# A change to a kernel

A Trainium2 kernel in raw Bass. Each change is traced through the code before it is run; then its result is given, and at the end why.

## The inputs

From the reference program:

~~~python
kernel_name = 'mk_flamingo_gated_d2_seqx_r4_698d0b'
~~~

The reference program's inputs, by name, type and shape:

~~~text
x: float32 [32, 112, 256]
ctx_768: float32 [32, 375, 192]
g_xattn: float32 [2]
g_ffn: float32 [2]
L0_xattn_Wq: float32 [256, 256]
L0_xattn_Wk: float32 [256, 192]
L0_xattn_Wv: float32 [256, 192]
L0_xattn_Wo: float32 [256, 256]
L0_xattn_bo: float32 [256]
L0_ffn_W: float32 [256, 256]
L0_ffn_b: float32 [256]
L0_ffn_lora_down: float32 [4, 100]
L0_ffn_lora_up: float32 [50, 4]
L0_ffn_down_aux: float32 [100, 256]
L0_ffn_up_aux: float32 [256, 50]
L1_xattn_Wq: float32 [256, 256]
L1_xattn_bq: float32 [256]
L1_xattn_Wk: float32 [192, 256]
L1_xattn_bk: float32 [256]
L1_xattn_Wv: float32 [192, 256]
L1_xattn_bv: float32 [256]
L1_ffn_W_qkv: float32 [256, 768]
L1_ffn_b_qkv: float32 [768]
L1_ffn_W_gate: float32 [256, 8]
L1_ffn_b_gate: float32 [8]
L1_ffn_W_experts: float32 [8, 256, 256]
L1_ffn_b_experts: float32 [8, 256]
~~~

## The kernel

This version passes the check below. Parts that the changes do not touch are left out, as marked.

~~~python
import math
from contextlib import ExitStack
import concourse.bass as bass
from concourse import mybir
F32 = mybir.dt.float32
F16 = mybir.dt.float16
U32 = mybir.dt.uint32
ALU = mybir.AluOpType
ACT = mybir.ActivationFunctionType
AX = mybir.AxisListType
P = 128
SX = 16.0
SW = 256.0
SM = 1024.0
STAGES = 5
SHIFT2 = math.log(16) * 4 * SX ** 2
EPS = 1e-5
DMA = 16
PEEL = 5
class Chain:
    def __init__(self, sem, steps, by=1):
        self.sem, self.steps, self.by = sem, steps.split(), by
    def after(self, step, b):
        return b * (self.by * len(self.steps)) + self.by * (self.steps.index(step) + 1)
def past(b):
    return not (isinstance(b, int) and b < 0)
def flamingo_kernel(nc, x, ctx_T, ctx_n, consts, consts16, k_init, gates, bias_rows, w_lin, lora_downT, down_aux, lora_upT, up_auxT,
                    w_l1v, w_l1qT, w_l1kT, b_l1q, w_qk, w_vg, b_stack, w_exp, b_exp, out):
    NB, LQ, D = x.shape
    _, LKP, NKC, DN = ctx_n.shape
    LK = LKP * NKC
    KD = D // P
    H0, HD0 = 4, D // 4
    H1, HD1 = 16, D // 16
    E = w_exp.shape[2]
    NG = 4
    with ExitStack() as ctx:
        def sb(name, shape, dt=F32):
            return ctx.enter_context(nc.sbuf_tensor(name, shape, dt))
        def pair(name, shape):
            return sb(name + "_hi", shape, F16), sb(name + "_lo", shape, F16)
        def chain(name, steps, by=1):
            return Chain(ctx.enter_context(nc.semaphore(name)), steps, by)
        def sem(name):
            return ctx.enter_context(nc.semaphore(name))
        quad = ctx.enter_context(nc.psum_tensor("quad", [P, 4, 512], F32))
        bankD, bankC, bankB, bankE = (ctx.enter_context(nc.psum_tensor(f"bank{n}", [P, 512], F32)) for n in "DCBE")
# ... lines 48 to 62 left out
        WQ, WK, WV, WO, WF = range(5)
# ... lines 64 to 68 left out
        RANK, UDIM = lora_upT.shape[0], up_auxT.shape[0]
# ... lines 70 to 74 left out
        NQK, NVG = 2 * D, D + E
        wqk, wvg = sb("wqk", [P, KD, NQK]), sb("wvg", [P, KD, NVG])
        wqk_hi, wqk_lo = pair("wqks", [P, KD, NQK])
        wvg_hi, wvg_lo = pair("wvgs", [P, KD, NVG])
        NST = DN + NQK + NVG
        stack_f = sb("stack_f", [2, NST])
        stack_h = sb("stack_h", [2, NST], F16)
        stack = sb("stack", [P, NST], F16)
        b_A = stack[:, 0:DN]
        b_qk = stack[:, DN:DN + NQK]
        b_vg = stack[:, DN + NQK:NST]
        wex = sb("wex", [P, KD, E, D])
        wex_hi, wex_lo = pair("wexs", [P, KD, E, D])
        bex = sb("bex", [P, D])
        bex16 = sb("bex16", [P, D], F16)
        ctf = sb("ctf", [P, KD, LK])
        kvA, kvB = sb("kvA", [P, 3, LK], F16), sb("kvB", [P, 3, LK], F16)
        kc0 = sb("kc0", [P, 2, LK], F16)
        kcA, kcB, kcm = (sb(n, [P, LK], F16) for n in ("kcA", "kcB", "kcm"))
        ctn = sb("ctn", [LKP, NKC, DN])
        k_hi, k_lo = pair("k", [P, KD, LK])
        v0 = sb("v0", [LKP, NKC, H0, HD0 + 1])
        xin, xg = sb("xin", [LQ, D]), sb("xg", [LQ, D])
        x1, x1g = sb("x1", [LQ, D]), sb("x1g", [LQ, D])
        x2, x2g = sb("x2", [LQ, D]), sb("x2g", [LQ, D])
        x3, acc, xout = sb("x3", [LQ, D]), sb("acc", [LQ, D]), sb("xout", [LQ, D])
        ln_st = [sb(f"ln{n}_st", [LQ, 6]) for n in range(4)]
        ln_mv = [sb(f"ln{n}_mv", [LQ, 2]) for n in range(4)]
        ln_ve = [sb(f"ln{n}_ve", [LQ, 1]) for n in range(4)]
        ln_rs = [sb(f"ln{n}_rs", [LQ, 1]) for n in range(4)]
        xn = [sb(f"xn{n}", [LQ, D]) for n in range(4)]
        xT = [pair(f"xT{n}", [P, KD, LQ]) for n in range(4)]
        q_hi, q_lo = pair("q", [P, KD, LQ])
        mx0, m0h = sb("mx0", [LQ, P]), sb("m0h", [P, LQ], F16)
        p0T = sb("p0T", [LKP, 2, NKC, 2, LQ])
        rec0, o0 = sb("rec0", [LQ, H0]), sb("o0", [LQ, D])
        oT_hi, oT_lo = pair("oT", [P, KD, LQ])
        qp_hi, qp_lo = pair("qp", [P, KD, LQ])
        mx1, m1h = sb("mx1", [LQ, 1]), sb("m1h", [P, LQ], F16)
        p1T = sb("p1T", [LKP, NKC, LQ])
        z = sb("z", [P, KD, LQ])
# ... lines 116 to 130 left out
        prep, prep_pe, prep_act, prep_pool = sem("prep_dve"), sem("prep_pe"), sem("prep_act"), sem("prep_pool")
        ct_in, cn_in, x_in = chain("ct_in", "c", DMA), chain("cn_in", "c", DMA), chain("x_in", "x", DMA)
# ... lines 133 to 135 left out
        ctT = [chain(f"ctT{n}", "hi lo") for n in range(2)]
        kps = chain("kps", "ps hi lo")
        vps = chain("vps", "ps copy")
# ... lines 139 to 168 left out
        def at(i):
            return [i - s if 0 <= i - s < NB else None for s in range(STAGES)]
        def iterations(eng, body):
            for i in range(PEEL):
                body(*at(i))
            with eng.Fori(PEEL, NB) as i:
                body(i, i - 1, i - 2, i - 3, i - 4)
            for i in range(NB, NB + STAGES - 1):
                body(*at(i))
        @block.sync
        def _(sp):
# ... lines 180 to 185 left out
            def load_ctx_T(b):
                if past(b - 1):
                    sp.wait_ge(ctT[0].sem, ctT[0].after("lo", b - 1))
                    sp.wait_ge(ctT[1].sem, ctT[1].after("lo", b - 1))
                sp.dma_start(ctf[:], ctx_T[b]).then_inc(ct_in.sem, DMA)
            def load_ctx_n(c):
                if past(c - 1):
                    sp.wait_ge(zs.sem, zs.after("ps", c - 1))
                sp.dma_start(ctn[:], ctx_n[c]).then_inc(cn_in.sem, DMA)
            def load_x(b):
                if past(b - 1):
                    sp.wait_ge(xg_s.sem, xg_s.after("sum", b - 1))
                    sp.wait_ge(ln[0].sem, ln[0].after("xn", b - 1))
                sp.dma_start(xin[:], x[b]).then_inc(x_in.sem, DMA)
            def copy_B_to_C(b):
                sp.wait_ge(copyAB.sem, copyAB.after("c", b))
                if past(b - 1):
                    sp.wait_ge(st1.sem, st1.after("ps", b - 1))
                sp.dma_start(kc0[:], kvB[:, 0:2, :]).then_inc(copyBC.sem, DMA)
                sp.dma_start(kcA[0:64, :], kvB[0:64, 2, :]).then_inc(copyBC.sem, DMA)
                sp.dma_start(kcA[64:P - 1, :], kvB[65:P, 2, :]).then_inc(copyBC.sem, DMA)
                sp.dma_start(kcB[0:64, :], kvB[0:64, 2, :]).then_inc(copyBC.sem, DMA)
                sp.dma_start(kcm[32:33, :], kvB[64:65, 2, :]).then_inc(copyBC.sem, DMA)
            def copy_A_to_B(a):
                sp.wait_ge(ctT[0].sem, ctT[0].after("lo", a))
                sp.wait_ge(ctT[1].sem, ctT[1].after("lo", a))
                if past(a - 1):
                    sp.wait_ge(copyBC.sem, copyBC.after("m", a - 1))
                sp.dma_start(kvB[:], kvA[:]).then_inc(copyAB.sem, DMA)
            def store(d):
                sp.wait_ge(fin.sem, fin.after("sum", d))
                sp.dma_start(out[d], xout[:]).then_inc(stored.sem, DMA)
# ... lines 218 to 228 left out
            def body(a, b, c, d, e, more):
                A, B, C, DD, EE = (v is not None for v in (a, b, c, d, e))
                if A: load_x(a)
                if C: load_ctx_n(c)
                if A and more: load_ctx_T(a + 1)
                if B: copy_B_to_C(b)
                if A: copy_A_to_B(a)
                if EE: store(e)
# ... lines 237 to 245 left out
        def _(pe):
            mm = pe.matmul
            def group(o, terms):
                for n, (w, m) in enumerate(terms):
                    last = mm(o, w, m, start=(n == 0), stop=(n == len(terms) - 1))
                return last
            def three(wh, wl, mh, ml):
                return [(wh, mh), (wh, ml), (wl, mh)]
# ... lines 254 to 265 left out
            pe.wait_ge(prep, PREP)
            pe.wait_ge(prep_pool, POOL_PREP)
            pe.wait_ge(loads[0], 7 * DMA)
            def kv_terms(w, cols, keys, stationary_w):
                wh, wl = lin_hi[:, w, :, cols], lin_lo[:, w, :, cols]
                xh, xl, xs = kvA[:, 0, keys], kvA[:, 1, keys], kvA[:, 2, keys]
                terms = [(wh[:, 0], xh), (wh[:, 0], xl), (wl[:, 0], xh), (wh[:, 1], xs), (wl[:, 1], xs)]
                return terms if stationary_w else [(m, w) for w, m in terms]
            def project_k(a):
                pe.wait_ge(ctT[0].sem, ctT[0].after("lo", a))
                pe.wait_ge(ctT[1].sem, ctT[1].after("lo", a))
                if past(a - 1):
                    pe.wait_ge(st0[0].sem, st0[0].after("exp", a - 1))
                for m in range(KD):
                    last = group(quad[:, m, 0:LK], kv_terms(WK, slice(m * P, (m + 1) * P), slice(0, LK), True))
                last.then_inc(kps.sem, 1)
            def project_v(a):
                if past(a - 1):
                    pe.wait_ge(st0[1].sem, st0[1].after("exp", a - 1))
                for c in range(NKC):
                    last = group(quad[0:LKP, 2 + c // 2, c % 2 * D:(c % 2 + 1) * D],
                                 kv_terms(WV, slice(0, D), slice(c * LKP, (c + 1) * LKP), False))
                last.then_inc(vps.sem, 1)
            def norm_T(n, b, bank, free, step, fb):
                pe.wait_ge(ln[n].sem, ln[n].after("xn", b))
                if past(fb):
                    pe.wait_ge(free.sem, free.after(step, fb))
                for c in range(KD):
                    last = pe.transpose(bank[:, c * LQ:(c + 1) * LQ], xn[n][:, c * P:(c + 1) * P], ident[0:LQ, 0:LQ])
                last.then_inc(xTs[n].sem, 1)
            def project_q(b):
                pe.wait_ge(xTs[0].sem, xTs[0].after("lo", b))
                h, l = xT[0]
                for m in range(KD):
                    cols = slice(m * P, (m + 1) * P)
                    last = group(bankB[:, m * LQ:(m + 1) * LQ], [t for c in range(KD) for t in three(
                        lin_hi[:, WQ, c, cols], lin_lo[:, WQ, c, cols], h[:, c, :], l[:, c, :])])
                last.then_inc(qs.sem, 1)
            def scores0(b):
                pe.wait_ge(qs.sem, qs.after("hi", b))
                pe.wait_ge(kps.sem, kps.after("lo", b))
                pe.wait_ge(vps.sem, vps.after("copy", b))
                if past(b - 3):
                    pe.wait_ge(st2[1].sem, st2[1].after("exp", b - 3))
                for h in range(H0):
                    r, c = slice(h % 2 * HD0, h % 2 * HD0 + HD0), h // 2
                    last = mm(quad[0:LQ, h, 0:LK], q_hi[r, c, :], k_hi[r, c, :], start=True, stop=True)
                    if h % 2:
                        last.then_inc(sh0[h // 2].sem, 1)
            def max0_T(b):
                pe.wait_ge(sh0[0].sem, sh0[0].after("max", b))
                pe.wait_ge(sh0[1].sem, sh0[1].after("max", b))
                pe.wait_ge(qs.sem, qs.after("lo", b))
                pe.transpose(bankB[:, 0:LQ], mx0[:], ident[0:LQ, 0:LQ]).then_inc(mt0.sem, 1)
# ... lines 320 to 332 left out
            def values0(b):
                pe.wait_ge(st0[0].sem, st0[0].after("exp", b))
                pe.wait_ge(st0[1].sem, st0[1].after("exp", b))
                for h in range(H0):
                    last = group(bankB[0:LQ, h * (HD0 + 1):(h + 1) * (HD0 + 1)],
                                 [(p0T[:, h % 2, c, h // 2, :], v0[:, c, h, :]) for c in range(NKC)])
                last.then_inc(pv0.sem, 1)
            def out0_T(b):
                pe.wait_ge(pv0.sem, pv0.after("norm", b))
                for c in range(KD):
                    last = pe.transpose(bankB[:, c * LQ:(c + 1) * LQ], o0[:, c * P:(c + 1) * P], ident[0:LQ, 0:LQ])
                last.then_inc(ot_s.sem, 1)
            def project_o(b):
                pe.wait_ge(ot_s.sem, ot_s.after("lo", b))
                group(bankB[0:LQ, 0:D], [t for c in range(KD) for t in three(
                    oT_hi[:, c, :], oT_lo[:, c, :], lin_hi[:, WO, c, :], lin_lo[:, WO, c, :])]).then_inc(wo_s.sem, 1)
            def ffn0(c_):
                pe.wait_ge(xTs[1].sem, xTs[1].after("lo", c_))
                h, l = xT[1]
                group(bankB[0:LQ, 0:D], [t for c in range(KD) for t in three(
                    h[:, c, :], l[:, c, :], lin_hi[:, WF, c, :], lin_lo[:, WF, c, :])]).then_inc(f0_s.sem, 1)
            def query_keys(c_):
                pe.wait_ge(xTs[2].sem, xTs[2].after("lo", c_))
                h, l = xT[2]
                for m in range(KD):
                    cols = slice(m * P, (m + 1) * P)
                    last = group(bankC[:, m * LQ:(m + 1) * LQ], [t for c in range(KD) for t in three(
                        A_hi[:, c, cols], A_lo[:, c, cols], h[:, c, :], l[:, c, :])] + [(b_A[:, cols], ones16)])
                last.then_inc(qps.sem, 1)
            def scores1(c_):
                pe.wait_ge(qps.sem, qps.after("lo", c_))
                pe.wait_ge(copyBC.sem, copyBC.after("m", c_))
                group(bankC[0:LQ, 0:LK], [(qp_hi[:, 0, :], kc0[:, 0, :]), (qp_hi[:, 1, :], kcA[:])]).then_inc(sh1.sem, 1)
            def max1_T(c_):
                pe.wait_ge(sh1.sem, sh1.after("max", c_))
                pe.transpose(bankC[0:1, 0:LQ], mx1[:], ident[0:LQ, 0:LQ]).then_inc(mt1.sem, 1)
            def scores1_T(c_):
                pe.wait_ge(mt1.sem, mt1.after("copy", c_))
                for c in range(NKC):
                    keys = slice(c * LKP, (c + 1) * LKP)
                    last = group(bankC[0:LKP, c * LQ:(c + 1) * LQ], [
                        (kc0[:, 0, keys], qp_hi[:, 0, :]), (kc0[:, 0, keys], qp_lo[:, 0, :]), (kc0[:, 1, keys], qp_hi[:, 0, :]),
                        (kcA[:, keys], qp_hi[:, 1, :]), (kcB[:, keys], qp_lo[:, 1, :]), (kcm[:, keys], m1h[:])])
                last.then_inc(st1.sem, 1)
            def sums1(c_):
                pe.wait_ge(st1.sem, st1.after("exp", c_))
                pe.wait_ge(cn_in.sem, cn_in.after("c", c_))
                for m in range(KD):
                    last = group(bankC[:, m * LQ:(m + 1) * LQ],
                                 [(ctn[:, c, m * P:(m + 1) * P], p1T[:, c, :]) for c in range(NKC)])
                last.then_inc(zs.sem, 1)
            def out1(c_):
                pe.wait_ge(zs.sem, zs.after("copy", c_))
                group(bankC[0:LQ, 0:D + 1], [(z[:, c, :], wv1[:, c, :]) for c in range(KD)]).then_inc(o1_s.sem, 1)
            def project_qk(d):
                pe.wait_ge(xTs[3].sem, xTs[3].after("lo", d))
                h, l = xT[3]
                for m in range(4):
                    cols = slice(m * P, (m + 1) * P)
                    last = group(bankD[:, m * LQ:(m + 1) * LQ], [t for c in range(KD) for t in three(
                        wqk_hi[:, c, cols], wqk_lo[:, c, cols], h[:, c, :], l[:, c, :])] + [(b_qk[:, cols], ones16)])
                last.then_inc(qk_s.sem, 1)
            def project_vg(d):
                pe.wait_ge(xTs[3].sem, xTs[3].after("lo", d))
                if past(d - 1):
                    pe.wait_ge(moe[NG - 1].sem, moe[NG - 1].after("odd", d - 1))
                h, l = xT[3]
                group(bankE[0:LQ, 0:NVG], [t for c in range(KD) for t in three(
                    h[:, c, :], l[:, c, :], wvg_hi[:, c, :], wvg_lo[:, c, :])] + [(ones16, b_vg)]).then_inc(vg_s.sem, 1)
            def scores2(d, a, b):
                pe.wait_ge(qk_s.sem, qk_s.after("khi", d))
                if a is not None:
                    pe.wait_ge(kps.sem, kps.after("lo", a))
                    pe.wait_ge(vps.sem, vps.after("copy", a))
                elif b is not None:
                    pe.wait_ge(st0[0].sem, st0[0].after("exp", b))
# ... lines 409 to 417 left out
            def max2_T(d):
                pe.wait_ge(sh2.sem, sh2.after("max_b", d))
                pe.wait_ge(acc_s.sem, acc_s.after("sum", d))
                pe.transpose(bankD[:, 0:LQ], mx2[:], ident[0:LQ, 0:LQ]).then_inc(mt2.sem, 1)
# ... lines 422 to 435 left out
            def experts(j, d):
                if j == 0:
                    pe.wait_ge(vg_s.sem, vg_s.after("exp", d))
                else:
                    pe.wait_ge(moe[j - 1].sem, moe[j - 1].after("odd", d))
                h, l = xT[3]
                cols = slice(2 * j, 2 * j + 2)
                group(bankE[0:LQ, 0:2 * D], [t for c in range(KD) for t in three(
                    h[:, c, :], l[:, c, :], wex_hi[:, c, cols].rearrange("p e n -> p (e n)"),
                    wex_lo[:, c, cols].rearrange("p e n -> p (e n)"))]).then_inc(moe[j].sem, 1)
            def values2(d):
                pe.wait_ge(st2[0].sem, st2[0].after("lo", d))
                pe.wait_ge(st2[1].sem, st2[1].after("lo", d))
                pe.wait_ge(vg_s.sem, vg_s.after("lo", d))
                pe.wait_ge(mt2.sem, mt2.after("copy", d))
                for h in range(H1):
                    c, n, s = h // 8, h % 8 // 2, h % 2
                    last = group(bankD[:, h * (HD1 + 1):(h + 1) * (HD1 + 1)], three(
                        p2_hi[:, n, 2 * c + s, :], p2_lo[:, n, 2 * c + s, :], v2_hi[:, h, :], v2_lo[:, h, :]))
                last.then_inc(pv2.sem, 1)
            def combine_T(d):
                pe.wait_ge(gate_s.sem, gate_s.after("bias", d))
                pe.wait_ge(qk_s.sem, qk_s.after("klo", d))
                pe.transpose(bankD[:, 0:LQ], cgb[:], ident[0:LQ, 0:LQ]).then_inc(cT_s.sem, 1)
            def expert_bias(d):
                pe.wait_ge(cT_s.sem, cT_s.after("copy", d))
                mm(bankD[0:LQ, 0:D], cT[:], bex16[:], start=True, stop=True).then_inc(cb_s.sem, 1)
            def body(a, b, c, d, e):
                A, B, C, DD, EE = (v is not None for v in (a, b, c, d, e))
                if EE: values2(e)
                if B: norm_T(0, b, bankB, f0_s, "x2", b - 1)
                if DD: norm_T(3, d, bankD, pv2, "norm", d - 1)
                if B: project_q(b)
                if DD: project_qk(d)
                if B: scores0(b)
                if DD: project_vg(d)
                if C: norm_T(2, c, bankC, o1_s, "x3", c - 1)
                if DD: experts(0, d)
                if B: max0_T(b)
                if C: query_keys(c)
                if B: scores0_T(0, b)
                if B: scores0_T(1, b)
                if C: scores1(c)
                if DD: experts(1, d)
                if A: project_k(a)
                if C: max1_T(c)
                if DD: combine_T(d)
                if DD: expert_bias(d)
                if A: project_v(a)
                if C: scores1_T(c)
                if B: values0(b)
                if C: sums1(c)
                if B: out0_T(b)
                if DD: scores2(d, a, b)
                if DD: experts(2, d)
                if DD: max2_T(d)
                if C: out1(c)
                if DD: scores2_T(d)
                if B: project_o(b)
                if B: norm_T(1, b, bankB, wo_s, "x1", b)
                if B: ffn0(b)
                if DD: experts(3, d)
            iterations(pe, body)
        @block.scalar
        def _(act):
            act.wait_ge(loads[0], 7 * DMA)
            act.activation(th[:], gate_in[:], ACT.Tanh).then_inc(prep_act, 1)
            def hi(ch, step, b, dst, src, scale, free, fstep, fb):
                act.wait_ge(ch.sem, ch.after(step, b))
                if past(fb):
                    act.wait_ge(free.sem, free.after(fstep, fb))
                act.activation(dst, src, ACT.Copy, scale=scale).then_inc(ch.sem, 1)
            def cols(bank, k, w, rows=P):
                return bank[0:rows, 0:k * w].rearrange("p (k w) -> p k w", k=k)
            def keys_hi(a):
                hi(kps, "ps", a, k_hi[:], quad[:, 0:2, 0:LK], 1 / SW, st0[1], "ps", a - 1)
            def values_copy(a):
                hi(vps, "ps", a, v0[:].rearrange("p c h e -> p (c h) e")[:, :, 0:HD0],
                   quad[0:LKP, 2:4, :].rearrange("p n (w e) -> p (n w) e", e=HD0)[:, 0:NKC * H0, :], 1 / (SX * SW), pv0, "ps",
                   a - 1)
            def max0_copy(b):
                hi(mt0, "ps", b, m0h[:], bankB[:, 0:LQ], 1 / SM, st0[1], "ps", b - 1)
            def exp0(g, b):
                act.wait_ge(st0[g].sem, st0[g].after("ps", b))
                if past(b - 1):
                    act.wait_ge(pv0.sem, pv0.after("ps", b - 1))
                cs = (slice(0, 2), slice(2, 3))[g]
                w = (4, 2)[g] * LQ
                act.activation(p0T[:, :, cs].rearrange("p r c j q -> p r (c j q)"), quad[0:LKP, 2 * g:2 * g + 2, 0:w],
                               ACT.Exp, scale=HD0 ** -0.5 / SX ** 2).then_inc(st0[g].sem, 1)
            def out0_hi(b):
                hi(ot_s, "ps", b, oT_hi[:], cols(bankB, KD, LQ), SX, wo_s, "ps", b - 1)
            def qp_first(c):
                act.wait_ge(qps.sem, qps.after("ps", c))
                if past(c - 1):
                    act.wait_ge(st1.sem, st1.after("ps", c - 1))
                act.activation(m1h[32:33, :], bankC[0:1, LQ:2 * LQ], ACT.Copy, scale=1 / SW).then_inc(qps.sem, 1)
            def max1_copy(c):
                hi(mt1, "ps", c, m1h[0:1, :], bankC[0:1, 0:LQ], 1 / SM, st1, "ps", c - 1)
            def exp1(c):
                act.wait_ge(st1.sem, st1.after("ps", c))
                if past(c - 1):
                    act.wait_ge(zs.sem, zs.after("ps", c - 1))
                act.activation(p1T[:], cols(bankC, NKC, LQ, LKP), ACT.Exp, scale=SX ** -2).then_inc(st1.sem, 1)
            def sums1_copy(c):
                hi(zs, "ps", c, z[:], cols(bankC, KD, LQ), 1.0, o1_s, "ps", c - 1)
            def qk_hi(d):
                act.wait_ge(qk_s.sem, qk_s.after("ps", d))
                if past(d - 1):
                    act.wait_ge(st2[0].sem, st2[0].after("ps", d - 1))
                for s in range(2):
                    last = act.activation(q2_hi[:, :, s, :], cols(bankD, KD, LQ), ACT.Identity, scale=parity[:, s:s + 1])
                last.then_inc(qk_s.sem, 1)
                act.activation(k2_hi[:], bankD[:, 2 * LQ:4 * LQ].rearrange("p (k w) -> p k w", k=KD), ACT.Copy,
                               scale=1 / SW).then_inc(qk_s.sem, 1)
            def v2_copy(d):
                act.wait_ge(vg_s.sem, vg_s.after("ps", d))
                if past(d - 1):
                    act.wait_ge(pv2.sem, pv2.after("ps", d - 1))
                act.activation(v2_hi[:, :, 0:HD1], bankE[0:LQ, 0:D].rearrange("p (h e) -> p h e", h=H1), ACT.Copy,
                               scale=1 / SW).then_inc(vg_s.sem, 1)
            def gate_exp(d):
                act.wait_ge(vg_s.sem, vg_s.after("negmax", d))
                if past(d - 1):
                    act.wait_ge(gate_s.sem, gate_s.after("recip", d - 1))
                act.activation(eg[:], bankE[0:LQ, D:D + E], ACT.Exp, bias=ng[:], scale=1 / (SX * SW), accum_out=sg[:])\
                    .then_inc(vg_s.sem, 1)
            def max2_copy(d):
                hi(mt2, "ps", d, m2h[:], bankD[:, 0:LQ], 1 / SM, st2[0], "ps", d - 1)
            def exp2(g, d):
                act.wait_ge(st2[0].sem, st2[0].after("ps", d))
                if past(d - 1):
                    act.wait_ge(pv2.sem, pv2.after("ps", d - 1))
                ps = quad[0:LQ, 2 * g:2 * g + 2, 0:4 * LQ].rearrange("p n (i q) -> p n i q", i=4)
                act.activation(p2_hi[:, 2 * g:2 * g + 2, :, 0:LQ], ps, ACT.Exp, scale=HD1 ** -0.5 / SX ** 2)\
                    .then_inc(st2[g].sem, 1)
                act.activation(p2T[:, 2 * g:2 * g + 2].rearrange("p n i q -> p n (i q)"),
                               quad[0:LQ, 2 * g:2 * g + 2, 0:4 * LQ], ACT.Exp, scale=HD1 ** -0.5 / SX ** 2)\
                    .then_inc(st2[g].sem, 1)
            def weigh_experts(j, d):
                act.wait_ge(moe[j].sem, moe[j].after("ps", d))
                act.wait_ge(gate_s.sem, gate_s.after("scaled", d))
                for n in range(2):
                    e = 2 * j + n
                    if past(d - 1):
                        act.wait_ge(moe_sum[j].sem, moe_sum[j].after("odd", d - 1))
                    act.activation(part[:, e, :], bankE[0:LQ, n * D:(n + 1) * D], ACT.Identity, scale=cgS[:, e:e + 1])\
                        .then_inc(moe[j].sem, 1)
            def xT_hi(n, b, bank, free, fstep):
                hi(xTs[n], "ps", b, xT[n][0][:], cols(bank, KD, LQ), SX, free, fstep, b - 1)
            def body(a, b, c, d, e):
                A, B, C, DD, EE = (v is not None for v in (a, b, c, d, e))
                if B: xT_hi(0, b, bankB, qs, "ps")
                if DD: xT_hi(3, d, bankD, moe[NG - 1], "ps")
                if B: hi(qs, "ps", b, q_hi[:], cols(bankB, KD, LQ), 1 / SW, st0[1], "ps", b - 1)
                if DD: qk_hi(d)
                if DD: v2_copy(d)
                if C: xT_hi(2, c, bankC, qps, "ps")
                if DD: gate_exp(d)
                if B: max0_copy(b)
                if C: qp_first(c)
                if C: hi(qps, "first", c, qp_hi[:], cols(bankC, KD, LQ), 1 / SW, st1, "ps", c - 1)
                if DD: weigh_experts(0, d)
                if B: exp0(0, b)
                if B: exp0(1, b)
                if C: max1_copy(c)
                if DD: weigh_experts(1, d)
                if A: keys_hi(a)
                if C: exp1(c)
                if A: values_copy(a)
                if C: sums1_copy(c)
                if B: out0_hi(b)
                if DD: max2_copy(d)
                if DD: weigh_experts(2, d)
                if B: xT_hi(1, b, bankB, f0_s, "ps")
                if DD: exp2(0, d)
                if DD: exp2(1, d)
                if DD: weigh_experts(3, d)
            iterations(act, body)
        @block.vector
        def _(dve):
            ts, stt, tt = dve.tensor_scalar, dve.scalar_tensor_tensor, dve.tensor_tensor
            done = [0]
            def prepared(ins):
                ins.then_inc(prep, 1)
                done[0] += 1
                dve.wait_ge(prep, done[0])
            def split_w(dh, dl, src, scale=SW):
                prepared(ts(dh, src, scale, None, ALU.mult))
                prepared(stt(dl, src, scale, dh, ALU.mult, ALU.subtract))
# ... lines 626 to 638 left out
            dve.wait_ge(loads[0], 7 * DMA)
            dve.wait_ge(prep_pool, POOL_PREP)
            prepared(ts(stack_f[:], stack_f[:], SW, None, ALU.mult))
            prepared(dve.tensor_copy(stack_h[:], stack_f[:]))
# ... lines 643 to 650 left out
            for n, s in enumerate((1 / (SX * SW), 1 / (SX * SW), 1.0, 1 / (SX * SW), 1.0)):
                prepared(ts(gsc[:, n:n + 1], th[:, min(n, 3):min(n, 3) + 1], s, None, ALU.mult))
            for n in range(3):
                prepared(ts(gbrow[:, n, :], brow[:, n, :], th[:, n:n + 1], None, ALU.mult))
            assert done[0] == PREP, done[0]
            def cols(bank, k, w, rows=P):
                return bank[0:rows, 0:k * w].rearrange("p (k w) -> p k w", k=k)
            def lo(ch, b, dst, src, scale, dst_hi, free, fstep, fb):
                dve.wait_ge(ch.sem, ch.after("hi", b))
                if past(fb):
                    dve.wait_ge(free.sem, free.after(fstep, fb))
                stt(dst, src, scale, dst_hi, ALU.mult, ALU.subtract).then_inc(ch.sem, 1)
            def stats(n, src, ready, step, b):
                dve.wait_ge(ready.sem, ready.after(step, b))
                if past(b - 1):
                    dve.wait_ge(ln[n].sem, ln[n].after("mean_var", b - 1))
                dve.bn_stats(ln_st[n][:], src[:]).then_inc(ln[n].sem, 1)
            def mean_var(n, b):
                dve.wait_ge(ln[n].sem, ln[n].after("stats", b))
                dve.nop(nofuse=True)
                dve.bn_aggr(ln_mv[n][:], ln_st[n][:]).then_inc(ln[n].sem, 1)
            def normalise(n, src, b):
                dve.wait_ge(ln[n].sem, ln[n].after("rstd", b))
                if past(b - 1):
                    dve.wait_ge(xTs[n].sem, xTs[n].after("ps", b - 1))
                ts(xn[n][:], src[:], ln_mv[n][:, 0:1], ln_rs[n][:], ALU.subtract, ALU.mult).then_inc(ln[n].sem, 1)
            def ctxT_lo(n, a):
                r = (slice(0, P), slice(64, P))[n]
                dve.wait_ge(ct_in.sem, ct_in.after("c", a))
                if past(a - 1):
                    dve.wait_ge(copyAB.sem, copyAB.after("c", a - 1))
                lo(ctT[n], a, kvA[r, 1 + n, :], ctf[r, n, :], SX, kvA[r, 2 * n, :], vps, "ps", a - 1)
            def keys_lo(a):
                lo(kps, a, k_lo[:], quad[:, 0:2, 0:LK], 1 / SW, k_hi[:], st0[1], "ps", a - 1)
            def max0(g, b):
                dve.wait_ge(sh0[g].sem, sh0[g].after("ps", b))
                if past(b - 1):
                    dve.wait_ge(mt0.sem, mt0.after("ps", b - 1))
                dve.tensor_reduce(mx0[:].rearrange("p (r j) -> p r j", r=2)[:, :, g], quad[0:LQ, 2 * g:2 * g + 2, 0:LK],
                                  AX.X, ALU.max).then_inc(sh0[g].sem, 1)
            def norm0(b):
                pv = bankB[0:LQ, 0:H0 * (HD0 + 1)].rearrange("p (h e) -> p h e", h=H0)
                dve.wait_ge(pv0.sem, pv0.after("ps", b))
                dve.reciprocal(rec0[:].rearrange("p (h o) -> p h o", o=1), pv[:, :, HD0:HD0 + 1]).then_inc(pv0.sem, 1)
                dve.wait_ge(pv0.sem, pv0.after("recip", b))
                if past(b - 1):
                    dve.wait_ge(ot_s.sem, ot_s.after("ps", b - 1))
                tt(o0[:].rearrange("p (h e) -> p h e", h=H0), pv[:, :, 0:HD0],
                   rec0[:].rearrange("p (h o) -> p h o", o=1).broadcast_to([LQ, H0, HD0]), ALU.mult).then_inc(pv0.sem, 1)
            def out0_lo(b):
                lo(ot_s, b, oT_lo[:], cols(bankB, KD, LQ), SX, oT_hi[:], wo_s, "ps", b - 1)
            def residual(ch, step, b, dst, bank, gate, base, base_s, frees):
                dve.wait_ge(ch.sem, ch.after("gated" if ch is o1_s else "ps", b))
                dve.wait_ge(base_s.sem, base_s.after("sum", b))
                for f, fs in frees:
                    if past(b - 1):
                        dve.wait_ge(f.sem, f.after(fs, b - 1))
                stt(dst[:], bank[0:LQ, 0:D], gate, base[:], ALU.mult, ALU.add).then_inc(ch.sem, 1)
            def max1(c):
                dve.wait_ge(sh1.sem, sh1.after("ps", c))
                if past(c - 1):
                    dve.wait_ge(mt1.sem, mt1.after("ps", c - 1))
                dve.tensor_reduce(mx1[:], bankC[0:LQ, 0:LK], AX.X, ALU.max).then_inc(sh1.sem, 1)
            def recip1(c):
                dve.wait_ge(o1_s.sem, o1_s.after("ps", c))
                dve.reciprocal(rr1[:], bankC[0:LQ, D:D + 1]).then_inc(o1_s.sem, 1)
                dve.wait_ge(o1_s.sem, o1_s.after("recip", c))
                ts(gr1[:], rr1[:], gsc[:, 2:3], None, ALU.mult).then_inc(o1_s.sem, 1)
            def qk_lo(d):
                dve.wait_ge(qk_s.sem, qk_s.after("khi", d))
                if past(d - 1):
                    dve.wait_ge(st2[0].sem, st2[0].after("ps", d - 1))
                for s in range(2):
                    last = stt(q2_lo[:, :, s, :], cols(bankD, KD, LQ), parity[:, s:s + 1], q2_hi[:, :, s, :], ALU.mult,
                               ALU.subtract)
                last.then_inc(qk_s.sem, 1)
                stt(k2_lo[:], bankD[:, 2 * LQ:4 * LQ].rearrange("p (k w) -> p k w", k=KD), 1 / SW, k2_hi[:], ALU.mult,
                    ALU.subtract).then_inc(qk_s.sem, 1)
            def v2_lower(d):
                dve.wait_ge(vg_s.sem, vg_s.after("v", d))
                if past(d - 1):
                    dve.wait_ge(pv2.sem, pv2.after("ps", d - 1))
                stt(v2_lo[:, :, 0:HD1], bankE[0:LQ, 0:D].rearrange("p (h e) -> p h e", h=H1), 1 / SW, v2_hi[:, :, 0:HD1],
                    ALU.mult, ALU.subtract).then_inc(vg_s.sem, 1)
            def probs2_lo(g, d):
                dve.wait_ge(st2[g].sem, st2[g].after("exp", d))
                if past(d - 1):
                    dve.wait_ge(pv2.sem, pv2.after("ps", d - 1))
                tt(p2_lo[:, 2 * g:2 * g + 2, :, 0:LQ].rearrange("p n i q -> p (n i) q"),
                   p2T[:, 2 * g:2 * g + 2].rearrange("p n i q -> p (n i) q"),
                   p2_hi[:, 2 * g:2 * g + 2, :, 0:LQ].rearrange("p n i q -> p (n i) q"), ALU.subtract).then_inc(st2[g].sem, 1)
            def gate_negmax(d):
                dve.wait_ge(vg_s.sem, vg_s.after("lo", d))
                if past(d - 1):
                    dve.wait_ge(vg_s.sem, vg_s.after("negmax", d - 1))
                dve.tensor_reduce(mg[:], bankE[0:LQ, D:D + E], AX.X, ALU.max).then_inc(vg_s.sem, 1)
                dve.wait_ge(vg_s.sem, vg_s.after("max", d))
                if past(d - 1):
                    dve.wait_ge(vg_s.sem, vg_s.after("exp", d - 1))
                ts(ng[:], mg[:], -1 / (SX * SW), None, ALU.mult).then_inc(vg_s.sem, 1)
            def gate_max(d):
                dve.wait_ge(vg_s.sem, vg_s.after("exp", d))
                if past(d - 1):
                    dve.wait_ge(gate_s.sem, gate_s.after("pick1", d - 1))
                dve.nop(nofuse=True)
                dve.max(top[:], eg[:]).then_inc(gate_s.sem, 1)
            def gate_index(d):
                dve.wait_ge(gate_s.sem, gate_s.after("top", d))
                dve.nop(nofuse=True)
                dve.max_index(topi[:], top[:], eg[:]).then_inc(gate_s.sem, 1)
            def gate_indexf(d):
                dve.wait_ge(gate_s.sem, gate_s.after("index", d))
                dve.tensor_copy(topf[:], topi[:, 0:2]).then_inc(gate_s.sem, 1)
            def gate_pick(d):
                dve.wait_ge(gate_s.sem, gate_s.after("indexf", d))
                if past(d - 1):
                    dve.wait_ge(gate_s.sem, gate_s.after("comb", d - 1))
                ts(pick0[:], iota, topf[:, 0:1], top[:, 0:1], ALU.is_equal, ALU.mult).then_inc(gate_s.sem, 1)
                ts(pick1[:], iota, topf[:, 1:2], top[:, 1:2], ALU.is_equal, ALU.mult).then_inc(gate_s.sem, 1)
            def gate_combine(d):
                dve.wait_ge(gate_s.sem, gate_s.after("pick1", d))
                if past(d - 1):
                    dve.wait_ge(gate_s.sem, gate_s.after("scaled", d - 1))
                tt(comb[:], pick0[:], pick1[:], ALU.add).then_inc(gate_s.sem, 1)
                dve.reciprocal(rsg[:], sg[:]).then_inc(gate_s.sem, 1)
            def gate_weights(d):
                dve.wait_ge(gate_s.sem, gate_s.after("recip", d))
                if past(d - 1):
                    dve.wait_ge(cT_s.sem, cT_s.after("ps", d - 1))
                ts(cgb[:].rearrange("p (t w) -> p t w", w=32)[:, 0:3, 0:E],
                   comb[:].rearrange("p (t e) -> p t e", t=1).broadcast_to([LQ, 3, E]), rsg[:], gsc[:, 4:5], ALU.mult, ALU.mult).then_inc(gate_s.sem, 1)
            def gate_scaled(d):
                dve.wait_ge(gate_s.sem, gate_s.after("bias", d))
                if past(d - 1):
                    dve.wait_ge(moe[NG - 1].sem, moe[NG - 1].after("odd", d - 1))
                ts(cgS[:], cgb[:, 0:E], 1 / (SX * SW), None, ALU.mult).then_inc(gate_s.sem, 1)
            def max2(d):
                dve.wait_ge(sh2.sem, sh2.after("ps", d))
                if past(d - 1):
                    dve.wait_ge(mt2.sem, mt2.after("ps", d - 1))
                for g in range(2):
                    dve.tensor_reduce(mx2[:].rearrange("p (n w) -> p n w", n=4)[:, 2 * g:2 * g + 2, 0:4],
                                      quad[0:LQ, 2 * g:2 * g + 2, 0:4 * LQ].rearrange("p n (i k) -> p n i k", i=4),
                                      AX.X, ALU.max).then_inc(sh2.sem, 1)
            def norm2(d):
                pv = bankD[0:LQ, 0:H1 * (HD1 + 1)].rearrange("p (h e) -> p h e", h=H1)
                dve.wait_ge(pv2.sem, pv2.after("ps", d))
                dve.reciprocal(rec2[:].rearrange("p (h o) -> p h o", o=1), pv[:, :, HD1:HD1 + 1]).then_inc(pv2.sem, 1)
                dve.wait_ge(pv2.sem, pv2.after("recip", d))
                ts(rec2[:], rec2[:], gsc[:, 4:5], None, ALU.mult).then_inc(pv2.sem, 1)
                dve.wait_ge(pv2.sem, pv2.after("gated", d))
                if past(d - 1):
                    dve.wait_ge(fin.sem, fin.after("sum", d - 1))
                tt(o2[:].rearrange("p (h e) -> p h e", h=H1), pv[:, :, 0:HD1],
                   rec2[:].rearrange("p (h o) -> p h o", o=1).broadcast_to([LQ, H1, HD1]), ALU.mult)\
                    .then_inc(pv2.sem, 1)
            def combine_copy(d):
                dve.wait_ge(cT_s.sem, cT_s.after("ps", d))
                if past(d - 1):
                    dve.wait_ge(cb_s.sem, cb_s.after("ps", d - 1))
                dve.tensor_copy(cT[:], bankD[:, 0:LQ]).then_inc(cT_s.sem, 1)
                dve.wait_ge(cT_s.sem, cT_s.after("hi", d))
                stt(cT[32:32 + E, :], bankD[32:32 + E, 0:LQ], 1.0, cT[32:32 + E, :], ALU.mult, ALU.subtract).then_inc(cT_s.sem, 1)
            def start_sum(d):
                dve.wait_ge(cb_s.sem, cb_s.after("ps", d))
                dve.wait_ge(o1_s.sem, o1_s.after("x3", d))
                if past(d - 1):
                    dve.wait_ge(fin.sem, fin.after("sum", d - 1))
                tt(acc[:], bankD[0:LQ, 0:D], x3[:], ALU.add).then_inc(acc_s.sem, 1)
            def xT_lo(n, b, bank, free, fstep):
                lo(xTs[n], b, xT[n][1][:], cols(bank, KD, LQ), SX, xT[n][0][:], free, fstep, b - 1)
            def body(a, b, c, d, e):
                A, B, C, DD, EE = (v is not None for v in (a, b, c, d, e))
                if EE: norm2(e)
                if DD: normalise(3, x3, d)
                if B: normalise(0, xin, b)
                if C: normalise(2, x2, c)
                if B: xT_lo(0, b, bankB, qs, "ps")
                if DD: xT_lo(3, d, bankD, moe[NG - 1], "ps")
                if B: lo(qs, b, q_lo[:], cols(bankB, KD, LQ), 1 / SW, q_hi[:], st0[1], "ps", b - 1)
                if B: max0(0, b)
                if B: max0(1, b)
                if DD: qk_lo(d)
                if DD: v2_lower(d)
                if DD: gate_negmax(d)
                if A: ctxT_lo(0, a)
                if A: ctxT_lo(1, a)
                if C: xT_lo(2, c, bankC, qps, "ps")
                if DD: gate_max(d)
                if DD: gate_index(d)
                if DD: gate_indexf(d)
                if A: stats(0, xin, x_in, "x", a)
                if DD: gate_pick(d)
                if C: lo(qps, c, qp_lo[:], cols(bankC, KD, LQ), 1 / SW, qp_hi[:], st1, "ps", c - 1)
                if DD: gate_combine(d)
                if DD: gate_weights(d)
                if DD: gate_scaled(d)
                if C: max1(c)
                if DD: combine_copy(d)
                if DD: start_sum(d)
                if A: mean_var(0, a)
                if A: keys_lo(a)
                if B: norm0(b)
                if B: out0_lo(b)
                if DD: max2(d)
                if C: recip1(c)
                if C: residual(o1_s, "x3", c, x3, bankC, gr1[:, 0:1], x2g, x2g_s, [(ln[3], "xn"), (acc_s, "sum")])
                if C: stats(3, x3, o1_s, "x3", c)
                if C: mean_var(3, c)
                if B: residual(wo_s, "x1", b, x1, bankB, gsc[:, 0:1], xg, xg_s, [(ln[1], "xn"), (x1g_s, "sum")])
                if B: stats(1, x1, wo_s, "x1", b)
                if B: mean_var(1, b)
                if B: normalise(1, x1, b)
                if B: xT_lo(1, b, bankB, f0_s, "ps")
                if B: residual(f0_s, "x2", b, x2, bankB, gsc[:, 1:2], x1g, x1g_s, [(ln[2], "xn"), (x2g_s, "sum")])
                if B: stats(2, x2, f0_s, "x2", b)
                if B: mean_var(2, b)
                if DD: probs2_lo(0, d)
                if DD: probs2_lo(1, d)
            iterations(dve, body)
        @block.gpsimd
        def _(pool):
            pool.memset(stack[:], 0.0).then_inc(prep_pool, 1)
            pool.memset(mx0[:], 0.0).then_inc(prep_pool, 1)
            pool.memset(mx2[:], 0.0).then_inc(prep_pool, 1)
            pool.memset(m1h[:], 0.0).then_inc(prep_pool, 1)
            pool.memset(cgb[:], 0.0).then_inc(prep_pool, 1)
            pool.memset(v0[:, :, :, HD0:HD0 + 1], 1.0).then_inc(prep_pool, 1)
            pool.memset(v2_hi[:, :, HD1:HD1 + 1], SX).then_inc(prep_pool, 1)
            pool.memset(v2_lo[:, :, HD1:HD1 + 1], 0.0).then_inc(prep_pool, 1)
            pool.memset(p2_hi[:], 0.0).then_inc(prep_pool, 1)
            pool.memset(p2_lo[:], 0.0).then_inc(prep_pool, 1)
            pool.wait_ge(prep_pool, 3)
            pool.memset(mx2[:].rearrange("p (n w) -> p n w", n=4)[:, :, 4:5], -SHIFT2).then_inc(prep_pool, 1)
            pool.wait_ge(prep, PREP)
            def rstd(n, b):
                pool.wait_ge(ln[n].sem, ln[n].after("mean_var", b))
                pool.nop(nofuse=True)
                pool.tensor_scalar(ln_ve[n][:], ln_mv[n][:, 1:2], EPS, None, ALU.add).then_inc(ln[n].sem, 1)
                pool.wait_ge(ln[n].sem, ln[n].after("var_eps", b))
                pool.tensor_tensor(ln_rs[n][:], ln_ve[n][:], minus_half, ALU.pow).then_inc(ln[n].sem, 1)
            def add_bias(dst, src, n, ch, b, ready, step, free, fstep):
                pool.wait_ge(ready.sem, ready.after(step, b))
                if past(b - 1):
                    pool.wait_ge(free.sem, free.after(fstep, b - 1))
                pool.tensor_tensor(dst[:], src[:], gbrow[:, n, :], ALU.add).then_inc(ch.sem, 1)
            def ctxT_hi(n, a):
                pool.wait_ge(ct_in.sem, ct_in.after("c", a))
                if past(a - 1):
                    pool.wait_ge(copyAB.sem, copyAB.after("c", a - 1))
                    pool.wait_ge(vps.sem, vps.after("ps", a - 1))
                pool.nop(nofuse=True)
                pool.tensor_scalar(kvA[:, 2 * n, :], ctf[:, n, :], SX, 0.0, ALU.mult, ALU.add).then_inc(ctT[n].sem, 1)
            def add_experts(j, d):
                before = acc_s if j == 0 else moe_sum[j - 1]
                pool.wait_ge(before.sem, before.after("sum" if j == 0 else "odd", d))
                for n, step in enumerate(("even", "odd")):
                    if n:
                        pool.wait_ge(moe_sum[j].sem, moe_sum[j].after("even", d))
                    pool.wait_ge(moe[j].sem, moe[j].after(step, d))
                    pool.tensor_tensor(acc[:], part[:, 2 * j + n, :], acc[:], ALU.add).then_inc(moe_sum[j].sem, 1)
            def finish(d):
                pool.wait_ge(pv2.sem, pv2.after("norm", d))
                pool.wait_ge(moe_sum[NG - 1].sem, moe_sum[NG - 1].after("odd", d))
                if past(d - 1):
                    pool.wait_ge(stored.sem, stored.after("c", d - 1))
                pool.tensor_tensor(xout[:], o2[:], acc[:], ALU.add).then_inc(fin.sem, 1)
            def body(a, b, c, d, e):
                A, B, C, DD, EE = (v is not None for v in (a, b, c, d, e))
                if EE: finish(e)
                if B: add_bias(xg, xin, 0, xg_s, b, x_in, "x", wo_s, "x1")
                if C: add_bias(x2g, x2, 2, x2g_s, c, f0_s, "x2", o1_s, "x3")
                if A: ctxT_hi(0, a)
                if A: ctxT_hi(1, a)
                if A: rstd(0, a)
                if DD: add_experts(0, d)
                if DD: add_experts(1, d)
                if DD: add_experts(2, d)
                if C: rstd(3, c)
                if B: rstd(1, b)
                if B: add_bias(x1g, x1, 1, x1g_s, b, wo_s, "x1", f0_s, "x2")
                if B: rstd(2, b)
                if DD: add_experts(3, d)
            iterations(pool, body)
PREP = 29
POOL_PREP = 11
_OUT = ((32, 112, 256), "float32")
def kernel(x, ctx_768, g_xattn, g_ffn, L0_xattn_Wq, L0_xattn_Wk, L0_xattn_Wv, L0_xattn_Wo, L0_xattn_bo, L0_ffn_W,
           L0_ffn_b, L0_ffn_lora_down, L0_ffn_lora_up, L0_ffn_down_aux, L0_ffn_up_aux, L1_xattn_Wq, L1_xattn_bq,
           L1_xattn_Wk, L1_xattn_bk, L1_xattn_Wv, L1_xattn_bv, L1_ffn_W_qkv, L1_ffn_b_qkv, L1_ffn_W_gate,
           L1_ffn_b_gate, L1_ffn_W_experts, L1_ffn_b_experts):
    import numpy as np
    import concourse.bacc as bacc
    from concourse.bass_utils import run_bass_kernel_spmd
    f = lambda a: np.ascontiguousarray(np.asarray(a))
    B, LQ, D = x.shape
    LK, DK = ctx_768.shape[1:]
    T = 128
    def rows(w):
        return w.reshape(-1, T, w.shape[1]).transpose(1, 0, 2)
    def dup(w):
        return rows(np.concatenate([w[:DK], w[T:DK]], axis=0))
    ctx = np.asarray(ctx_768)
    ctx_T = np.concatenate([ctx, ctx[:, :, T:DK]], axis=2).transpose(0, 2, 1).reshape(B, 2, T, LK).transpose(0, 2, 1, 3)
    ctx_n = np.zeros((B, LK, 2 * T), np.float32)
    ctx_n[:, :, :DK] = ctx
    ctx_n[:, :, DK] = 1.0
    ctx_n = ctx_n.reshape(B, 3, LK // 3, 2 * T).transpose(0, 2, 1, 3)
    E = L1_ffn_W_gate.shape[1]
    consts = np.zeros((T, T + 4 + E), np.float32)
# ... lines 961 to 966 left out
    LKP = LK // 3
# ... lines 968 to 1013 left out
    args = {n: nc.dram_tensor("in_" + n, v.shape, mybir.dt.from_np(v.dtype), kind="ExternalInput").ap()
            for n, v in arrays.items()}
    out = nc.dram_tensor("out_x", _OUT[0], F32, kind="ExternalOutput").ap()
# ... lines 1017 to 1020 left out
~~~

## The check

Each version is built for the chip and then run in the instruction-level simulator with its race detector on. The run must end, and the outputs must be finite and agree with the reference within bounds. A version can fail by a data race, a semaphore race, a deadlock, NaN or inf, wrong values, a read of memory that it has not written, or a refusal by the build. The simulator fills memory that was never written with NaN and refuses most reads of bytes that still belong to an earlier tile.

## Change 1, to the kernel above

~~~diff
--- before.py
+++ after.py
@@ -89,6 +89,7 @@
         bex16 = sb("bex16", [P, D], F16)
         ctf = sb("ctf", [P, KD, LK])
         kvA, kvB = sb("kvA", [P, 3, LK], F16), sb("kvB", [P, 3, LK], F16)
+        kvs = sb("kvs", [P, LK], F16)
         kc0 = sb("kc0", [P, 2, LK], F16)
         kcA, kcB, kcm = (sb(n, [P, LK], F16) for n in ("kcA", "kcB", "kcm"))
         ctn = sb("ctn", [LKP, NKC, DN])
@@ -507,6 +508,11 @@
                 act.activation(dst, src, ACT.Copy, scale=scale).then_inc(ch.sem, 1)
             def cols(bank, k, w, rows=P):
                 return bank[0:rows, 0:k * w].rearrange("p (k w) -> p k w", k=k)
+            def ctxT_hi(a):
+                act.wait_ge(ct_in.sem, ct_in.after("c", a))
+                if past(a - 1):
+                    act.wait_ge(ctT[1].sem, ctT[1].after("lo", a - 1))
+                act.activation(kvs[64:P, :], ctf[64:P, 1, :], ACT.Copy, scale=SX).then_inc(ctT[1].sem, 1)
             def keys_hi(a):
                 hi(kps, "ps", a, k_hi[:], quad[:, 0:2, 0:LK], 1 / SW, st0[1], "ps", a - 1)
             def values_copy(a):
@@ -594,6 +600,7 @@
                 if DD: gate_exp(d)
                 if B: max0_copy(b)
                 if C: qp_first(c)
+                if A: ctxT_hi(a)
                 if C: hi(qps, "first", c, qp_hi[:], cols(bankC, KD, LQ), 1 / SW, st1, "ps", c - 1)
                 if DD: weigh_experts(0, d)
                 if B: exp0(0, b)
@@ -675,11 +682,10 @@
                     dve.wait_ge(xTs[n].sem, xTs[n].after("ps", b - 1))
                 ts(xn[n][:], src[:], ln_mv[n][:, 0:1], ln_rs[n][:], ALU.subtract, ALU.mult).then_inc(ln[n].sem, 1)
             def ctxT_lo(n, a):
-                r = (slice(0, P), slice(64, P))[n]
                 dve.wait_ge(ct_in.sem, ct_in.after("c", a))
                 if past(a - 1):
                     dve.wait_ge(copyAB.sem, copyAB.after("c", a - 1))
-                lo(ctT[n], a, kvA[r, 1 + n, :], ctf[r, n, :], SX, kvA[r, 2 * n, :], vps, "ps", a - 1)
+                lo(ctT[n], a, kvA[:, 1 + n, :], ctf[:, n, :], SX, (kvA[:, 0, :], kvs[:])[n], vps, "ps", a - 1)
             def keys_lo(a):
                 lo(kps, a, k_lo[:], quad[:, 0:2, 0:LK], 1 / SW, k_hi[:], st0[1], "ps", a - 1)
             def max0(g, b):
@@ -872,6 +878,7 @@
         def _(pool):
             pool.memset(stack[:], 0.0).then_inc(prep_pool, 1)
             pool.memset(mx0[:], 0.0).then_inc(prep_pool, 1)
+            pool.memset(kvs[:], 0.0).then_inc(prep_pool, 1)
             pool.memset(mx2[:], 0.0).then_inc(prep_pool, 1)
             pool.memset(m1h[:], 0.0).then_inc(prep_pool, 1)
             pool.memset(cgb[:], 0.0).then_inc(prep_pool, 1)
@@ -880,7 +887,7 @@
             pool.memset(v2_lo[:, :, HD1:HD1 + 1], 0.0).then_inc(prep_pool, 1)
             pool.memset(p2_hi[:], 0.0).then_inc(prep_pool, 1)
             pool.memset(p2_lo[:], 0.0).then_inc(prep_pool, 1)
-            pool.wait_ge(prep_pool, 3)
+            pool.wait_ge(prep_pool, 4)
             pool.memset(mx2[:].rearrange("p (n w) -> p n w", n=4)[:, :, 4:5], -SHIFT2).then_inc(prep_pool, 1)
             pool.wait_ge(prep, PREP)
             def rstd(n, b):
@@ -894,13 +901,13 @@
                 if past(b - 1):
                     pool.wait_ge(free.sem, free.after(fstep, b - 1))
                 pool.tensor_tensor(dst[:], src[:], gbrow[:, n, :], ALU.add).then_inc(ch.sem, 1)
-            def ctxT_hi(n, a):
+            def ctxT_hi(a):
                 pool.wait_ge(ct_in.sem, ct_in.after("c", a))
                 if past(a - 1):
                     pool.wait_ge(copyAB.sem, copyAB.after("c", a - 1))
                     pool.wait_ge(vps.sem, vps.after("ps", a - 1))
                 pool.nop(nofuse=True)
-                pool.tensor_scalar(kvA[:, 2 * n, :], ctf[:, n, :], SX, 0.0, ALU.mult, ALU.add).then_inc(ctT[n].sem, 1)
+                pool.tensor_scalar(kvA[:, 0, :], ctf[:, 0, :], SX, 0.0, ALU.mult, ALU.add).then_inc(ctT[0].sem, 1)
             def add_experts(j, d):
                 before = acc_s if j == 0 else moe_sum[j - 1]
                 pool.wait_ge(before.sem, before.after("sum" if j == 0 else "odd", d))
@@ -920,8 +927,7 @@
                 if EE: finish(e)
                 if B: add_bias(xg, xin, 0, xg_s, b, x_in, "x", wo_s, "x1")
                 if C: add_bias(x2g, x2, 2, x2g_s, c, f0_s, "x2", o1_s, "x3")
-                if A: ctxT_hi(0, a)
-                if A: ctxT_hi(1, a)
+                if A: ctxT_hi(a)
                 if A: rstd(0, a)
                 if DD: add_experts(0, d)
                 if DD: add_experts(1, d)
@@ -933,7 +939,7 @@
                 if DD: add_experts(3, d)
             iterations(pool, body)
 PREP = 29
-POOL_PREP = 11
+POOL_PREP = 12
 _OUT = ((32, 112, 256), "float32")
 def kernel(x, ctx_768, g_xattn, g_ffn, L0_xattn_Wq, L0_xattn_Wk, L0_xattn_Wv, L0_xattn_Wo, L0_xattn_bo, L0_ffn_W,
            L0_ffn_b, L0_ffn_lora_down, L0_ffn_lora_up, L0_ffn_down_aux, L0_ffn_up_aux, L1_xattn_Wq, L1_xattn_bq,
~~~

### Trace

**1. The hunks, in order.**
- A new SBUF buffer `kvs`, `[P, LK]` F16, is added.
- ACT gains `ctxT_hi(a)`. It writes `kvs[64:P, :]` from `ctf[64:P, 1, :]` and increments `ctT[1]`.
- The ACT body calls it directly after `qp_first(c)` and before the `qps` "hi" copy.
- DVE `ctxT_lo(n, a)` loses its slice `r`. For n=1 it writes all of `kvA[:, 2, :]` and subtracts `kvs[:]`.
- Pool gains `memset(kvs[:])` in third place. Its own wait goes from 3 to 4.
- Pool `ctxT_hi` keeps only plane 0 and `ctT[0]`. The second call leaves the body.
- `POOL_PREP` goes from 11 to 12.

**2. Arithmetic of plane 2.** The host puts channels T..DK of the context in partitions 0-63 of chunk 1 and duplicates them in 64-127. Before, Pool wrote hi everywhere in `kvA[:, 2, :]`, and DVE replaced partitions 64-127 by `ctf*SX - hi`. Now partitions 0-63 of `kvs` are zero, so DVE writes `ctf*16 - 0` rounded to F16, which is hi. Partitions 64-127 get `ctf*16 - kvs`, which is lo. The kept planes have the same meaning for `kv_terms`, for `copy_A_to_B` and for `copy_B_to_C`. Values are sound.

**3. Operand legality.** The ACT instruction reads and writes SBUF, both starting at partition 64, F32 in and F16 out. The DVE n=1 form has both SBUF inputs, `ctf[:, 1, :]` and `kvs[:]`, starting at partition 0, hence in the same quadrant. The different-quadrant hang of VectorE does not arise. `kvs` adds LK*2 bytes per partition, which is small.

**4. Counts in the preparation.** Pool memsets: stack, mx0, kvs, mx2, m1h, cgb, v0, v2_hi, v2_lo, p2_hi, p2_lo make 11, and the -SHIFT2 memset makes 12. `POOL_PREP = 12` agrees. The second mx2 memset must follow the first, now number 4. `wait_ge(prep_pool, 4)` covers it.

**5. Reuse of `kvs` and of plane 2.** ACT overwrites `kvs` for a only after `ctT[1].after("lo", a - 1)`, at value 2a, the increment of the DVE read. DVE writes `kvA[:, 2, :]` after `copyAB.after("c", a - 1)` and, through `lo`, after `vps.after("ps", a - 1)`. That covers the DMA reader and the PE readers of trip a-1. The Pool waits that went with the removed plane-1 call are therefore matched on DVE. `ctf` is reloaded only after both "lo" steps, and `ctT[1]` "lo" follows the ACT read through "hi". These close.

**6. First write of `kvs` by ACT.** Does anything order Pool's `memset(kvs[:])`, which covers partitions 64-127 too, before ACT's write at a=0? ACT waits `loads[0]` at 7*DMA, runs the Tanh, and in trip 0 every earlier call is skipped since b, c, d, e are None. `ctxT_hi(0)` then waits only for `ct_in.after("c", 0)` = 16. `load_ctx_T(0)` has no wait of its own. ACT never waits on `prep_pool`. PE and DVE do wait on it, but ACT has met no PE or DVE step by then. The printed lines give no order between the two writes. The prologue of SP is left out (lines 180-185 and 218-228), so an order carried by the DMA that fills `ctf` cannot be excluded. In time, the memset is the third Pool instruction, while ACT waits behind several loads. This stays open as a probable race.

**7. Position of the new ACT call.** The "hi" of `ctT[1]` used to come from Pool, early in its body. It now stands in the ACT queue behind `qp_first(c)`. ACT's stream is in order, so a wait that is not met there blocks everything after it. The DVE body has this order:
- `if A: ctxT_lo(0, a)`
- `if A: ctxT_lo(1, a)`
- `if C: xT_lo(2, c, bankC, qps, "ps")`

The question is whether `qp_first(c)` needs anything that DVE produces after `ctxT_lo(1, a)`.

**8. Trips 0 and 1.** Trip 0 has a=0 only. ACT runs `ctxT_hi(0)`, `ctT[1]` becomes 1, and DVE's `lo` makes it 2. Trip 1 has a=1, b=0. Before `ctxT_hi(1)` ACT has `xT_hi(0, 0)`, the `qs` hi copy and `max0_copy(0)`. The last needs `mt0` "ps", and so `max0` for both g and `qs` "lo". DVE issues all of these before `ctxT_lo`. No cycle arises; `ctT[1]` reaches 4.

**9. Trip 2: a=2, b=1, c=0.**
- DVE reaches `ctxT_lo(1, 2)`. Inside `lo` it waits for `ctT[1].after("hi", 2)` = 2*2+1 = 5. The count is 4.
- The only increment from 4 to 5 is ACT's `ctxT_hi(2)`. In the ACT queue it stands after `qp_first(0)`.
- `qp_first(0)` executes `act.wait_ge(qps.sem, qps.after("ps", 0))`.
- That increment comes from PE `query_keys(0)`, whose first line is `pe.wait_ge(xTs[2].sem, xTs[2].after("lo", c_))`.
- The "lo" step of `xTs[2]` comes from DVE `xT_lo(2, 0, ...)`, which stands behind `ctxT_lo(1, 2)` in the DVE queue.

The cycle closes: DVE waits for ACT, ACT for PE, PE for DVE. Each link is a blocking wait in an in-order stream, and no other engine increments these steps. It is independent of timing.

**10. Could an earlier trip have advanced one of these?** `xTs[2]` for c=0 has no earlier producer, because stage C begins in trip 2. `qps` "ps" for 0 has none either. `ctxT_hi(2)` is called once, in ACT's trip 2. ACT's earlier `xT_hi(2, 0)` supplies "hi" only; "lo" is still missing. The trip is one of the five peeled ones, with constant arguments.

**11. The other moved waits.** Pool's remaining `ctxT_hi` keeps its waits and feeds only `ctT[0]`, which DVE meets before the blocked point. `gate_exp(d)`, also ahead of the ACT call, needs `vg_s` "negmax", which DVE issues earlier in its body, so it adds no second cycle.

**12. Weighing.** Two faults remain. The cycle of step 9 is certain on every schedule. The unordered memset of step 6 would be met earlier, in trip 0, if the detector judges by ordering alone and the unseen SP prologue orders nothing. The certain fault ranks above the possible one. The forecast is that the run stops in trip 2 with DVE, ACT and PE waiting on one another, the race on `kvs` being the main alternative.

Verdict before the run: it deadlocks (chance of passing: 2 in 100).

### Result

The version failed with a data race.

~~~text
RaceCondition: Single-core race (core 0)
WRITE(kvs) without proper synchronization with prior op WRITE(kvs) which is Pool instruction #7, but this WRITE is only synchronized with Pool instructions through #4.
Prior Instruction I-4555 :  PL Memset out=[dt.float16@kvs_set:[[375, 128], [1, 375]]] mode=Const constant=0  update:S[prep_pool]++1
Current Instruction I-2718 : ACT Activation wait:S[ct_in]>=16 out=[dt.float16@kvs_set+24000:[[375, 64], [1, 375]]] in=[dt.float32@ctf_set+48375:[[750, 64], [1, 375]], 0, 16, 0] func=ActivationFunctionType.Copy  update:S[ctT1]++1
~~~

## Trying a fix

Step 6 found the race: Pool `memset(kvs[:])` (#7 in the message) and ACT's write at `kvs_set+24000`, partition 64 of 375-element rows, are unordered; ACT has only `ct_in>=16` and sync through Pool #4. ACT must wait for the memset. Step 9's cycle needs `ctxT_hi(a)` before `qp_first(c)`.

~~~diff
--- before.py
+++ after.py
@@ -501,4 +501,5 @@
         def _(act):
             act.wait_ge(loads[0], 7 * DMA)
+            act.wait_ge(prep_pool, POOL_PREP)
             act.activation(th[:], gate_in[:], ACT.Tanh).then_inc(prep_act, 1)
             def hi(ch, step, b, dst, src, scale, free, fstep, fb):
@@ -600,6 +601,6 @@
                 if DD: gate_exp(d)
                 if B: max0_copy(b)
+                if A: ctxT_hi(a)
                 if C: qp_first(c)
-                if A: ctxT_hi(a)
                 if C: hi(qps, "first", c, qp_hi[:], cols(bankC, KD, LQ), 1 / SW, st1, "ps", c - 1)
                 if DD: weigh_experts(0, d)
~~~

ACT waits for all 12 Pool preparation increments, which need nothing from ACT, so both `kvs` writes are ordered. Ahead of the moved call, ACT needs only DVE steps issued before `ctxT_lo(1, a)`; `max0_copy(b)` needs `max0` and `qs` "lo", both earlier. The cycle opens. The counts on `ctT[1]` stay the same. The remaining risk is a left-out line or a further race on `kvs` or `kvA` that the first stop hid, which looks small. Chance of passing: 90 in 100.

The patched version passed the check.

The run confirms that no race on `kvs` and no deadlock remains; the patched version was not run on a chip. The wait cures the race, and the moved call opens the cycle, though neither hunk was run alone. A wait for 3 would cover the `kvs` memset; `POOL_PREP` also orders ACT after Pool's later memsets, which the race does not require.

## Why change 1 failed

The deciding rule, from the message and the code: a write needs a wait chain from every earlier write of the same bytes by another engine. Before the change Pool wrote the hi part straight into `kvA`, and no printed line cleared that buffer, so no clearing had to be ordered before that write; DVE's later write to the same plane was ordered by its wait for the "hi" step of `ctT[1]`. For the second fault, a call in an in-order queue must stand ahead of every wait that depends on its own result.

The result on a chip could be wrong. The Trainium skill's architecture overview says engines run in parallel, ordered only by semaphores, and calls unsynchronised access to the same memory a real hazard. A memset landing after the activation would zero the hi part, so `ctxT_lo(1, 0)` would store hi in place of lo on partitions 64-127. The loads ahead of ACT make that unlikely in time, but nothing printed forbids it.

The trace in hindsight. Step 6 found the exact pair, then left it "open as a probable race" with a remark on timing. Step 12 ranked the cycle above it. Lateness of the loads orders nothing. The printed ACT code has no wait on `prep_pool`, and `load_ctx_T(0)` takes none in its function; only an order carried by the SP prologue, which is left out, could have closed the race. The race also sits in trip 0, while the cycle needs trip 2, so an unclosed race is met first. A comparison with `m1h` would have helped: Pool also clears it, but ACT writes it only after PE results, and PE waits for `POOL_PREP`. `kvs` had no such path.

The cycle of step 9 holds on recount (count 4, wait for 5), though no run shows it, since the race stopped the run.

To carry over. When a write moves to an engine and its target is a new buffer cleared by another engine, check that the writing engine itself has a wait chain from the clearing, in the first trip, where stage guards skip the waits that would otherwise carry it. An unordered pair in an early trip, unless a line not seen orders it, is met before a deadlock in a later one.
